# A change to a kernel

A Trainium2 kernel in Tile. Each change is traced through the code before it is run; then its result is given, and at the end why.

## The inputs

From the reference program:

~~~python
kernel_name = 'mk_adj_preln_d2_adj_256_8f8e17'
def setup_inputs(seed: int = 0):
    np.random.seed(seed)
    _w = jnp.asarray
    def _rec_inputs():
        import jax
        import jax.numpy as jnp
        _gk = jax.random.key(seed)
        x = -0.0005207 + 1.001 * jax.random.normal(jax.random.fold_in(_gk, 1), (8, 2048, 256), jnp.float32)
        _w = (1.0 + jnp.arange(2048, dtype=jnp.float32)) ** -0.5
        _w = _w / _w.mean()
        _pij = jnp.clip(0.0078125 * _w[:, None] * _w[None, :], 0.0, 1.0)
        _a = jax.random.uniform(jax.random.fold_in(_gk, 2), (2048, 2048)) < _pij
        adj = _a.astype(jnp.int32)
        return x, adj
    x, adj = _rec_inputs()
    def _L0_gnn_setup():
        import jax, jax.numpy as jnp
        import numpy as np
        import math
        CHUNK = 256
        NUM_HEADS = 4
        EPS = 1e-05
        key = jax.random.key(seed)
        ks = jax.random.split(key, 12)
        B, N, F = (4, 2048, 256)
        x = jax.random.normal(ks[0], (B, N, F), dtype=jnp.float32)
        adj_matrix = jax.random.randint(ks[1], (N, N), 0, 2, dtype=jnp.int32)
        s = 1.0 / math.sqrt(F)
        Wq = jax.random.normal(ks[2], (F, F), dtype=jnp.float32) * s
        bq = jnp.zeros((F,), dtype=jnp.float32)
        Wk = jax.random.normal(ks[3], (F, F), dtype=jnp.float32) * s
        bk = jnp.zeros((F,), dtype=jnp.float32)
        Wv = jax.random.normal(ks[4], (F, F), dtype=jnp.float32) * s
        bv = jnp.zeros((F,), dtype=jnp.float32)
        Wo = jax.random.normal(ks[5], (F, F), dtype=jnp.float32) * s
        bo = jnp.zeros((F,), dtype=jnp.float32)
        gamma = jnp.ones((F,), dtype=jnp.float32)
        beta = jnp.zeros((F,), dtype=jnp.float32)
        return {'x': x, 'adj_matrix': adj_matrix, 'Wq': Wq, 'bq': bq, 'Wk': Wk, 'bk': bk, 'Wv': Wv, 'bv': bv, 'Wo': Wo, 'bo': bo, 'gamma': gamma, 'beta': beta}
    _L0_gnn_all = _L0_gnn_setup()
    _L0_gnn_in = {k: v for k, v in _L0_gnn_all.items() if k in ('Wq', 'bq', 'Wk', 'bk', 'Wv', 'bv', 'Wo', 'bo', 'gamma', 'beta', )}
    del _L0_gnn_all
    def _L1_gnn_setup():
        import jax, jax.numpy as jnp
        import numpy as np
        IN_F = 256
        OUT_F = 256
        ALPHA = 0.01
        NEG_INF = -1000000000.0
        key = jax.random.key(seed)
        k_inp, k_adj, k_W, k_a = jax.random.split(key, 4)
        inp = jax.random.normal(k_inp, (8, 2048, IN_F), dtype=jnp.float32)
        adj = jax.random.randint(k_adj, (2048, 2048), 0, 2, dtype=jnp.int32)
        gain = 1.414
        lim_W = gain * np.sqrt(6.0 / (IN_F + OUT_F))
        W = jax.random.uniform(k_W, (IN_F, OUT_F), minval=-lim_W, maxval=lim_W, dtype=jnp.float32)
        lim_a = gain * np.sqrt(6.0 / (2 * OUT_F + 1))
        a = jax.random.uniform(k_a, (2 * OUT_F, 1), minval=-lim_a, maxval=lim_a, dtype=jnp.float32)
        return {'inp': inp, 'adj': adj, 'W': W, 'a': a}
    _L1_gnn_all = _L1_gnn_setup()
    _L1_gnn_in = {k: v for k, v in _L1_gnn_all.items() if k in ('W', 'a', )}
    del _L1_gnn_all
    return {
        "x": x,
        "adj": adj,
        "L0_gnn_Wq": _L0_gnn_in["Wq"],
        "L0_gnn_bq": _L0_gnn_in["bq"],
        "L0_gnn_Wk": _L0_gnn_in["Wk"],
        "L0_gnn_bk": _L0_gnn_in["bk"],
        "L0_gnn_Wv": _L0_gnn_in["Wv"],
        "L0_gnn_bv": _L0_gnn_in["bv"],
        "L0_gnn_Wo": _L0_gnn_in["Wo"],
        "L0_gnn_bo": _L0_gnn_in["bo"],
        "L0_gnn_gamma": _L0_gnn_in["gamma"],
        "L0_gnn_beta": _L0_gnn_in["beta"],
        "L1_gnn_W": _L1_gnn_in["W"],
        "L1_gnn_a": _L1_gnn_in["a"],
    }
~~~

## The kernel

This version passes the check below.

~~~python
from contextlib import ExitStack
import concourse.bass as bass
import concourse.tile as tile
from concourse import mybir
from concourse.masks import make_identity
from concourse._compat import with_exitstack
F32 = mybir.dt.float32
BF16 = mybir.dt.bfloat16
I32 = mybir.dt.int32
I8 = mybir.dt.int8
AF = mybir.ActivationFunctionType
ALU = mybir.AluOpType
AX = mybir.AxisListType
PSUM = bass.MemoryType.PSUM
P = 128
EPS = 1e-5
HEADS = 4
CHUNK = 256
CLIP = 10.0
SLOPE = 0.01
SHIFT = 30.0
@with_exitstack
def gnn_two_layers(
    ctx: ExitStack,
    tc: tile.TileContext,
    x: bass.AP,
    adj: bass.AP,
    wq: bass.AP,
    bq: bass.AP,
    wk: bass.AP,
    bk: bass.AP,
    wv: bass.AP,
    bv: bass.AP,
    wo: bass.AP,
    bo: bass.AP,
    gamma: bass.AP,
    beta: bass.AP,
    w1: bass.AP,
    a1: bass.AP,
    out: bass.AP,
):
    nc = tc.nc
    B, N, F = x.shape
    FC = F // P
    DH = F // HEADS
    NP = HEADS // 2
    NT = N // P
    NB = 512
    TB = NB // P
    NNB = N // NB
    NCH = N // CHUNK
    KT = CHUNK // P
    SC = float(DH) ** 0.5
    assert F == 256 and DH == 64 and N % NB == 0 and KT == 2
    const = ctx.enter_context(tc.tile_pool(name="const", bufs=1))
    xpool = ctx.enter_context(tc.tile_pool(name="xpool", bufs=2))
    small = ctx.enter_context(tc.tile_pool(name="small", bufs=4))
    ps = ctx.enter_context(tc.tile_pool(name="ps", bufs=2, space=PSUM))
    def ps_s():
        return ps.tile([P, 2, 512], F32, tag="s", name="ps_s")
    def ps_m():
        return ps.tile([P, 512], F32, tag="m", name="ps_m", bufs=4)
    nc.scalar.preload_act_table_set("natural_log_exp_and_others")
    work = ctx.enter_context(tc.tile_pool(name="work", bufs=2, reuse_waits="tile"))
    ident = const.tile([P, P], F32, name="ident")
    make_identity(nc, ident)
    ident_b = const.tile([P, P], BF16, name="ident_b")
    nc.vector.tensor_copy(ident_b, ident)
    neghalf = const.tile([P, TB], F32, name="neghalf")
    nc.gpsimd.memset(neghalf, -0.5)
    negshift = const.tile([P, 1], F32, name="negshift")
    nc.gpsimd.memset(negshift, -SHIFT)
    ones = const.tile([P, DH], F32, name="ones")
    nc.gpsimd.memset(ones, 1.0)
    wqT = const.tile([P, FC, F], F32, name="wqT")
    wkT = const.tile([P, FC, F], F32, name="wkT")
    wvT = const.tile([P, FC, F], F32, name="wvT")
    woT = const.tile([P, FC, F], F32, name="woT")
    w1s = const.tile([P, FC, F + 2], F32, name="w1s")
    bounds = [const.tile([P, NT, NB], I8, name=f"bound{nb}") for nb in range(NNB)]
    lone = const.tile([P, NT], F32, name="lone")
    missing = const.tile([P, NT, 2], F32, name="missing")
    g = const.tile([P, NT, F + 1], F32, name="g")
    nc.gpsimd.memset(g[:, :, F:F + 1], 1.0)
    def row(src):
        return bass.AP(tensor=src.tensor, offset=src.offset, ap=[[0, P], [1, F]])
    def row_bcast(src, name):
        t = const.tile([P, F], F32, name=name)
        nc.sync.dma_start(t, row(src))
        return t
    def column(src, name):
        t = const.tile([P, FC], F32, name=name)
        nc.sync.dma_start(t, src.rearrange("(c p) -> p c", p=P))
        return t
    def load_x(b, nb, tag, bufs):
        t = xpool.tile([P, TB, F], F32, tag=tag, name=tag, bufs=bufs)
        nc.sync.dma_start(t, x[b, nb * NB:(nb + 1) * NB, :].rearrange("(t p) f -> p t f", p=P))
        return t
    def hn_tile(name="hn"):
        return work.tile([P, 2, F], F32, tag="hn", name=name, bufs=5)
    def first(piece):
        piece.first = True
        return piece
    def load_weight(w):
        raw = hn_tile("raw")
        nc.sync.dma_start(raw, w.rearrange("(c p) f -> p c f", p=P))
        return raw
    def turn_weight(raw, wT):
        pt = ps_m()
        for di in range(FC):
            for do in range(FC):
                k = di * FC + do
                nc.tensor.transpose(pt[:, k * P:(k + 1) * P], raw[:, do, di * P:(di + 1) * P], ident)
        nc.vector.tensor_copy(wT.rearrange("p c f -> p (c f)"), pt)
    HALF = N // 2
    def load_rows(t, half):
        rows = xpool.tile([P, HALF], I32, tag="x", name="rows", bufs=NNB)
        nc.sync.dma_start(rows, adj[t * P:(t + 1) * P, half * HALF:(half + 1) * HALF])
        return rows
    def missing_of(rows, t, half):
        z = work.tile([P, HALF], BF16, tag="hn", name="z", bufs=5)
        nc.vector.tensor_scalar(
            z, rows, 0.0, 0.0, op0=ALU.is_equal, op1=ALU.add, accum_out=missing[:, t, half:half + 1]
        )
        return z
    def turn_missing(z):
        pt = ps.tile([P, 8, P], BF16, tag="m", name="ps_z", bufs=4)
        for k in range(8):
            nc.tensor.transpose(pt[:, k, :], z[:, k * P:(k + 1) * P], ident_b)
        return pt
    def keep_bounds(pt, t, half):
        nc.scalar.activation(
            bounds[t // TB][:, half * 8:(half + 1) * 8, (t % TB) * P:(t % TB + 1) * P], pt, AF.Copy,
            scale=-2.0 * CLIP * SC, bias=CLIP * SC,
        )
    def find_lone():
        nc.vector.tensor_reduce(lone, missing, AX.X, ALU.add)
        nc.vector.tensor_scalar(lone, lone, float(N), None, op0=ALU.is_equal)
    def adjacency(t0):
        got = {}
        parts = [(t0 + i, half) for i in range(TB) for half in range(2)]
        def load(i):
            got[i] = load_rows(*parts[i])
        def find(i):
            got[i] = missing_of(got[i], *parts[i])
        def turn(i):
            got[i] = turn_missing(got[i])
        def keep(i):
            keep_bounds(got.pop(i), *parts[i])
        todo = {}
        for i in range(len(parts)):
            for at, piece in ((2 * i - 4, load), (2 * i, find), (2 * i, turn)):
                todo.setdefault(at, []).append(lambda piece=piece, i=i: piece(i))
            todo.setdefault(2 * i + 1, []).append(first(lambda i=i: keep(i)))
        return todo
    def norm_stats(t4, mv, tiles):
        for t in tiles:
            stats = small.tile([P, 6], F32, tag="stats", name="stats")
            nc.vector.bn_stats(stats, t4[:, t, :])
            nc.vector.bn_aggr(mv[:, t, :], stats)
    def norm_power(mv, rn):
        ve = small.tile([P, TB], F32, tag="ve", name="ve", bufs=2)
        nc.vector.tensor_scalar_add(ve, mv[:, :, 1], EPS)
        nc.gpsimd.tensor_tensor(rn[:, 0, :], ve, neghalf, op=ALU.pow)
    def norm_shift(mv, rn):
        nc.vector.scalar_tensor_tensor(
            rn[:, 1, :], mv[:, :, 0], -1.0, rn[:, 0, :], op0=ALU.mult, op1=ALU.mult
        )
    def norm_tiles(tag, bufs):
        mv = small.tile([P, TB, 2], F32, tag="mv", name="mv")
        rn = small.tile([P, 2, TB], F32, tag=tag, name=tag, bufs=bufs)
        return mv, rn
    def normed(t4, rn, t2):
        hn = hn_tile()
        for i in range(2):
            t = 2 * t2 + i
            nc.scalar.activation(
                hn[:, i, :], t4[:, t, :], AF.Relu, bias=rn[:, 1, t:t + 1], scale=rn[:, 0, t:t + 1]
            )
        return hn
    def transposed(hns, c):
        pt = ps_m()
        for t in range(TB):
            nc.tensor.transpose(pt[:, t * P:(t + 1) * P], hns[t // 2][:, t % 2, c * P:(c + 1) * P], ident)
        return pt
    class Projection:
        def __init__(self, b):
            self.b = b
            self.q = self.k = self.v = None
            self.x, self.mv, self.rn, self.hns, self.hT = {}, {}, {}, {}, {}
        def load(self, nb):
            self.x[nb] = load_x(self.b, nb, "xp", 2)
        def stats(self, nb, tiles):
            if tiles[0] == 0:
                self.mv[nb], self.rn[nb] = norm_tiles("krn", 2 * NNB)
            norm_stats(self.x[nb], self.mv[nb], tiles)
            if tiles[-1] == TB - 1:
                norm_power(self.mv[nb], self.rn[nb])
        def shift(self, nb):
            norm_shift(self.mv[nb], self.rn[nb])
        def norm(self, nb, t2):
            self.hns.setdefault(nb, []).append(normed(self.x[nb], self.rn[nb], t2))
        def turn(self, nb, c):
            if c == 0:
                self.hT[nb] = work.tile([P, FC, NB], F32, tag="hT", name="hT")
            pt = transposed(self.hns[nb], c)
            if c == 0:
                nc.vector.tensor_copy(self.hT[nb][:, 0, :], pt)
            else:
                nc.scalar.activation(self.hT[nb][:, 1, :], pt, AF.Copy)
        def tiles(self):
            self.q = [work.tile([P, N], F32, tag=f"q{i}", name=f"q{i}", bufs=1) for i in range(NP)]
            self.k = [work.tile([P, N], F32, tag=f"k{i}", name=f"k{i}", bufs=1) for i in range(NP)]
        def qk(self, nb):
            cols = slice(nb * NB, (nb + 1) * NB)
            for w, b_c, dst in ((wqT, bq_c, self.q), (wkT, bk_c, self.k)):
                for do in range(FC):
                    pp = ps_m()
                    for di in range(FC):
                        nc.tensor.matmul(
                            pp, w[:, di, do * P:(do + 1) * P], self.hT[nb][:, di, :],
                            start=di == 0, stop=di == FC - 1,
                        )
                    nc.scalar.activation(dst[do][:, cols], pp, AF.Identity, bias=b_c[:, do:do + 1])
        def values(self, nb):
            if self.v is None:
                self.v = work.tile([P, NT, F], F32, tag="v", name="v", bufs=1)
            for t2 in range(TB // 2):
                pp = ps_m()
                for i in range(2):
                    t = 2 * t2 + i
                    for di in range(FC):
                        nc.tensor.matmul(
                            pp[:, i * F:(i + 1) * F], self.hT[nb][:, di, t * P:(t + 1) * P], wvT[:, di, :],
                            start=di == 0, stop=di == FC - 1,
                        )
                t0 = nb * TB + 2 * t2
                nc.vector.tensor_tensor(
                    self.v[:, t0:t0 + 2, :], pp.rearrange("p (i f) -> p i f", i=2),
                    bv_r[:, None, :].to_broadcast([P, 2, F]), op=ALU.add,
                )
    class Attention:
        STEPS = [(nb, p, j) for nb in range(NNB) for p in range(NP) for j in range(NCH)]
        def __init__(self, proj):
            self.q, self.k, self.v = proj.q, proj.k, proj.v
            self.es, self.both, self.num, self.rz, self.ctxT = {}, {}, {}, {}, {}
        def front(self, n):
            nb, p, j = self.STEPS[n]
            ss = []
            for kt in range(KT):
                mt = j * KT + kt
                s = ps_s()
                for i in range(2):
                    nc.tensor.matmul(
                        s[:, i, :], self.k[p][i * DH:(i + 1) * DH, mt * P:(mt + 1) * P],
                        self.q[p][i * DH:(i + 1) * DH, nb * NB:(nb + 1) * NB], start=True, stop=True,
                    )
                ss.append(s)
            es = self.es[n] = []
            for kt in range(KT):
                mt = j * KT + kt
                e = work.tile([P, 2, NB], F32, tag="e", name="e", bufs=6)
                nc.vector.scalar_tensor_tensor(
                    e, ss[kt], -CLIP * SC, bounds[nb][:, mt, :][:, None, :].to_broadcast([P, 2, NB]),
                    op0=ALU.max, op1=ALU.min,
                )
                nc.scalar.activation(e, e, AF.Exp, scale=1.0 / SC)
                es.append(e)
            both = self.both[n] = work.tile([P, 2, NB], F32, tag="both", name="both")
            nc.gpsimd.tensor_tensor(both, es[0], es[1], op=ALU.add)
        def back(self, n):
            nb, p, j = self.STEPS[n]
            es, both = self.es.pop(n), self.both.pop(n)
            num = self.num[n] = ps_m()
            for kt in range(KT):
                for i in range(2):
                    h = 2 * p + i
                    nc.tensor.matmul(
                        num[i * DH:(i + 1) * DH, :], self.v[:, j * KT + kt, h * DH:(h + 1) * DH],
                        es[kt][:, i, :], start=kt == 0, stop=kt == KT - 1,
                    )
            total = ps_m()
            for i in range(2):
                nc.tensor.matmul(total[i * DH:(i + 1) * DH, :], ones, both[:, i, :], start=True, stop=True)
            rz = self.rz[n] = work.tile([P, NB], F32, tag="rz", name="rz", bufs=3)
            nc.scalar.activation(rz, total, AF.Ln)
            nc.scalar.activation(rz, rz, AF.Exp, scale=-1.0)
        def close(self, n):
            nb, p, j = self.STEPS[n]
            num, rz = self.num.pop(n), self.rz.pop(n)
            if (p, j) == (0, 0):
                self.ctxT[nb] = work.tile([P, NP, NB], F32, tag="ctx", name="ctxT")
            dst = self.ctxT[nb][:, p, :]
            if j == 0:
                nc.vector.tensor_tensor(dst, num, rz, op=ALU.mult)
            else:
                nc.vector.tensor_tensor(rz, num, rz, op=ALU.mult)
                nc.gpsimd.tensor_tensor(dst, dst, rz, op=ALU.add)
    class Between:
        def __init__(self, nb, proj, attention, sd, sums):
            self.nb, self.proj, self.attention, self.sd, self.sums = nb, proj, attention, sd, sums
            self.hn0, self.pp, self.hns = {}, {}, []
        def load(self):
            self.x4 = load_x(self.proj.b, self.nb, "x", NNB)
        def residual(self, t2):
            self.hn0[t2] = normed(self.x4, self.proj.rn[self.nb], t2)
        def output(self, t2):
            ctxT = self.attention.ctxT[self.nb]
            pp = self.pp[t2] = ps_m()
            for i in range(2):
                t = 2 * t2 + i
                for c in range(FC):
                    nc.tensor.matmul(
                        pp[:, i * F:(i + 1) * F], ctxT[:, c, t * P:(t + 1) * P], woT[:, c, :],
                        start=c == 0, stop=c == FC - 1,
                    )
        def take(self, t2):
            if t2 == 0:
                self.o4 = work.tile([P, TB, F], F32, tag="o4", name="o4", bufs=1)
                self.mv, self.rn = norm_tiles("rn", 4)
            nc.vector.tensor_tensor(
                self.o4[:, 2 * t2:2 * t2 + 2, :], self.pp[t2].rearrange("p (i f) -> p i f", i=2),
                self.hn0[t2], op=ALU.add,
            )
        def bias(self):
            nc.vector.tensor_tensor(
                self.o4, self.o4, bo_r[:, None, :].to_broadcast([P, TB, F]), op=ALU.add
            )
        def stats(self, tiles):
            norm_stats(self.o4, self.mv, tiles)
            if tiles[-1] == TB - 1:
                norm_power(self.mv, self.rn)
        def shift(self):
            norm_shift(self.mv, self.rn)
        def scaled(self):
            for t in range(TB):
                o = self.o4[:, t, :]
                nc.scalar.activation(
                    o, o, AF.Identity, bias=self.rn[:, 1, t:t + 1], scale=self.rn[:, 0, t:t + 1]
                )
        def gamma(self):
            nc.vector.tensor_tensor(
                self.o4, self.o4, gamma_r[:, None, :].to_broadcast([P, TB, F]), op=ALU.mult
            )
        def beta(self):
            nc.vector.tensor_tensor(
                self.o4, self.o4, beta_r[:, None, :].to_broadcast([P, TB, F]), op=ALU.add
            )
        def add(self):
            nc.gpsimd.tensor_tensor(self.x4, self.x4, self.o4, op=ALU.add)
        def stats1(self, tiles):
            if tiles[0] == 0:
                self.mv1, self.rn1 = norm_tiles("rn", 4)
            norm_stats(self.x4, self.mv1, tiles)
            if tiles[-1] == TB - 1:
                norm_power(self.mv1, self.rn1)
        def shift1(self):
            norm_shift(self.mv1, self.rn1)
        def norm1(self, t2):
            self.hns.append(normed(self.x4, self.rn1, t2))
        def turn1(self, c):
            self.pt = transposed(self.hns, c)
        def keep1(self, c):
            if c == 0:
                self.hT = work.tile([P, FC, NB], F32, tag="hT", name="hT")
            nc.scalar.activation(
                self.hT[:, c, :], self.pt, AF.Copy, accum_out=self.sums[:, self.nb, c:c + 1]
            )
        def values(self, t):
            pp = self.pp[t] = ps_m()
            for di in range(FC):
                nc.tensor.matmul(
                    pp[:, 0:F + 2], self.hT[:, di, t * P:(t + 1) * P], w1s[:, di, :],
                    start=di == 0, stop=di == FC - 1,
                )
        def keep(self, t):
            pp = self.pp[t]
            at = self.nb * TB + t
            nc.scalar.activation(g[:, at, 0:F], pp[:, 0:F], AF.Copy)
            nc.vector.tensor_copy(self.sd[:, :, at], pp[:, F:F + 2])
        def beside(self):
            return {
                0: [self.load],
                2: [lambda: self.residual(0), lambda: self.output(0)],
                3: [lambda: self.take(0), lambda: self.residual(1), lambda: self.output(1)],
                4: [lambda: self.take(1)],
                5: [self.bias],
                6: [lambda: self.stats(range(0, 2))],
                7: [lambda: self.stats(range(2, 4))],
                8: [self.shift, self.scaled],
                9: [self.gamma],
                10: [self.beta, self.add],
                11: [lambda: self.stats1(range(0, 2))],
                12: [lambda: self.stats1(range(2, 4))],
                13: [self.shift1, lambda: self.norm1(0), lambda: self.norm1(1)],
                14: [lambda: self.turn1(0)],
                15: [lambda: self.keep1(0), lambda: self.turn1(1)],
                16: [lambda: self.keep1(1), lambda: self.values(0)],
                17: [lambda: self.keep(0), lambda: self.values(1)],
                18: [lambda: self.keep(1), lambda: self.values(2)],
                19: [lambda: self.keep(2), lambda: self.values(3)],
                20: [lambda: self.keep(3)],
            }
    class Layer1:
        def __init__(self, b, xs, sd, sums):
            self.b, self.xs, self.sd, self.sums = b, xs, sd, sums
            self.src = {}
        def mean(self):
            hsum = small.tile([P, FC], F32, tag="hsum", name="hsum", bufs=1)
            nc.vector.tensor_reduce(hsum, self.sums.rearrange("p n c -> p c n"), AX.X, ALU.add)
            pm = ps_m()[:, 0:F]
            for c in range(FC):
                nc.tensor.matmul(
                    pm, hsum[:, c:c + 1].to_broadcast([P, P]), w1s[:, c, 0:F], start=c == 0, stop=c == FC - 1
                )
            self.average = work.tile([P, F], F32, tag="mean", name="mean", bufs=1)
            nc.scalar.activation(self.average, pm, AF.Relu, scale=1.0 / N)
        def targets(self):
            self.cd = small.tile([P, 2, NT], F32, tag="cd", name="cd", bufs=2)
            nc.scalar.activation(self.cd[:, 0, :], self.sd[:, 1, :], AF.Exp)
            nc.scalar.activation(self.cd[:, 1, :], self.sd[:, 1, :], AF.Exp, scale=SLOPE, bias=negshift)
        def sources(self, nb):
            pt = ps_m() if nb < 2 or nb % 2 else ps_s()[:, 0, :]
            for i in range(TB):
                t = TB * nb + i
                nc.tensor.transpose(
                    pt[:, i * P:(i + 1) * P], self.sd[:, 0, t:t + 1].to_broadcast([P, P]), ident
                )
            self.src[nb] = work.tile([P, NB], F32, tag="hn", name="src", bufs=5)
            nc.scalar.activation(self.src[nb], pt, AF.Exp, scale=1.0 - SLOPE, bias=negshift)
        def weights(self, nb, j2):
            w = work.tile([P, 2, NB], F32, tag="e", name="w", bufs=6)
            for i in range(2):
                j = 2 * j2 + i
                nc.vector.tensor_scalar(
                    w[:, i, :], self.src[nb], self.cd[:, 0, j:j + 1], self.cd[:, 1, j:j + 1],
                    op0=ALU.mult, op1=ALU.max,
                )
            nc.vector.scalar_tensor_tensor(
                w, bounds[nb][:, 2 * j2:2 * j2 + 2, :], 0.0, w, op0=ALU.is_gt, op1=ALU.mult
            )
            return w
        def accumulators(self, nb):
            if nb % 2 == 0:
                return [a[:, i, :] for a in (ps_s(), ps_s()) for i in range(2)]
            return [ps_m() for _ in range(TB)]
        def products(self, accs, w, j2):
            for i in range(2):
                j = 2 * j2 + i
                for t in range(TB):
                    nc.tensor.matmul(
                        accs[t][:, 0:F + 1], w[:, i, t * P:(t + 1) * P], g[:, j, :],
                        start=j == 0, stop=j == NT - 1,
                    )
        def finish(self, nb, accs):
            x4 = self.xs[nb]
            for t in range(TB):
                acc = accs[t]
                rz = small.tile([P, 1], F32, tag="rz1", name="rz1")
                nc.vector.tensor_scalar(rz, acc[:, F:F + 1], 1e-37, None, op0=ALU.max)
                nc.vector.reciprocal(rz, rz)
                r = work.tile([P, F], F32, tag="r", name="r")
                nc.scalar.activation(r, acc[:, 0:F], AF.Relu, scale=rz)
                nc.vector.scalar_tensor_tensor(
                    r, self.average, lone[:, nb * TB + t:nb * TB + t + 1], r, op0=ALU.mult, op1=ALU.add
                )
                nc.gpsimd.tensor_tensor(x4[:, t, :], x4[:, t, :], r, op=ALU.add)
            nc.sync.dma_start(out[self.b, nb * NB:(nb + 1) * NB, :].rearrange("(t p) f -> p t f", p=P), x4)
    E = mybir.EngineType
    ctx.enter_context(tc.manual_schedule(engines={E.PE, E.DVE, E.Activation, E.Pool}))
    STEPS = len(Attention.STEPS)
    PER = STEPS // NNB
    proj = Projection(0)
    raws = {}
    proj.load(0)
    for name, w in (("q", wq), ("k", wk), ("v", wv)):
        raws[name] = load_weight(w)
    bq_c = column(bq, "bq_c")
    bk_c = column(bk, "bk_c")
    bv_r = row_bcast(bv, "bv_r")
    proj.load(1)
    nearest = [(t, half) for t in range(TB) for half in range(2)]
    rows = {i: load_rows(*nearest[i]) for i in range(4)}
    proj.stats(0, range(TB))
    for name, wT in (("q", wqT), ("k", wkT), ("v", wvT)):
        turn_weight(raws[name], wT)
    proj.shift(0)
    proj.norm(0, 0)
    proj.norm(0, 1)
    proj.turn(0, 0)
    proj.turn(0, 1)
    proj.tiles()
    bo_r = row_bcast(bo, "bo_r")
    gamma_r = row_bcast(gamma, "gamma_r")
    beta_r = row_bcast(beta, "beta_r")
    for nb in range(NNB):
        if nb + 1 < NNB:
            proj.stats(nb + 1, range(TB))
            proj.shift(nb + 1)
            proj.norm(nb + 1, 0)
            proj.norm(nb + 1, 1)
        for i in (2 * nb, 2 * nb + 1):
            pt = turn_missing(missing_of(rows.pop(i), *nearest[i]))
            keep_bounds(pt, *nearest[i])
            if i + 4 < len(nearest):
                rows[i + 4] = load_rows(*nearest[i + 4])
        proj.qk(nb)
        if nb + 1 < NNB:
            proj.turn(nb + 1, 0)
            proj.turn(nb + 1, 1)
        if nb + 2 < NNB:
            proj.load(nb + 2)
        proj.values(nb)
    def layer1_weight():
        nc.sync.dma_start(w1s[:, :, 0:F], w1.rearrange("(c p) f -> p c f", p=P))
    def layer1_vector(i):
        a_r = work.tile([P, F], F32, tag="r", name="a_r")
        nc.sync.dma_start(a_r, row(a1[i * F:(i + 1) * F, 0]))
        prod = hn_tile("prod")
        for c in range(FC):
            nc.vector.scalar_tensor_tensor(
                prod[:, c, :], w1s[:, c, 0:F], 1.0, a_r, op0=ALU.mult, op1=ALU.mult,
                accum_out=w1s[:, c, F + i:F + i + 1],
            )
    once = {
        1: [lambda: raws.update(o=load_weight(wo)), layer1_weight],
        4: [lambda: turn_weight(raws["o"], woT)],
        5: [lambda: layer1_vector(0)],
        6: [lambda: layer1_vector(1)],
        NNB * PER - PER: [find_lone],
    }
    for nb in range(1, NNB):
        for at, pieces in adjacency(nb * TB).items():
            once.setdefault(max((nb - 1) * PER + at, 0), []).extend(pieces)
    for piece in once.pop(0):
        piece()
    att = Attention(proj)
    att.front(0)
    for b in range(B):
        sd = small.tile([P, 2, NT], F32, tag="sd", name="sd", bufs=2)
        sums = small.tile([P, NNB, FC], F32, tag="sums", name="sums", bufs=2)
        blocks = [Between(nb, proj, att, sd, sums) for nb in range(NNB)]
        last = blocks[NNB - 1]
        ahead = Projection(b + 1) if b + 1 < B else None
        todo = {}
        def at(n, *pieces):
            todo.setdefault(n, []).extend(pieces)
        for nb in range(NNB - 1):
            for n, pieces in blocks[nb].beside().items():
                at((nb + 1) * PER + n, *pieces)
        if b == 0:
            for n, pieces in once.items():
                at(n, *pieces)
        at(STEPS - 6, last.load)
        at(STEPS, lambda: last.residual(0), lambda: last.residual(1))
        if ahead:
            for nb in range(NNB):
                start = 2 + PER * nb - (nb > 0)
                if nb == 0:
                    ahead.load(0)
                else:
                    at(start - 8, lambda nb=nb: ahead.load(nb))
                at(start, lambda nb=nb: ahead.stats(nb, range(0, 2)))
                at(start + 1, lambda nb=nb: ahead.stats(nb, range(2, 4)))
                at(start + 2, lambda nb=nb: ahead.shift(nb))
            at(STEPS - 11, lambda: ahead.load(0))
            at(STEPS - 10, lambda: ahead.load(1))
            at(STEPS - 5, lambda: ahead.norm(0, 0))
            at(STEPS - 4, lambda: ahead.norm(0, 1))
            at(STEPS - 3, lambda: ahead.turn(0, 0))
            at(STEPS - 2, lambda: ahead.turn(0, 1))
        for n in range(1, STEPS + 1):
            pieces = todo.pop(n, [])
            for piece in pieces:
                if hasattr(piece, "first"):
                    piece()
            if n < STEPS:
                att.front(n)
            att.back(n - 1)
            if n >= 2:
                att.close(n - 2)
            for piece in pieces:
                if not hasattr(piece, "first"):
                    piece()
        late = [piece for n in sorted(todo) for piece in todo[n]]
        def some(k):
            for _ in range(min(k, len(late))):
                late.pop(0)()
        att.close(STEPS - 1)
        if ahead:
            ahead.norm(1, 0)
            ahead.norm(1, 1)
            ahead.tiles()
            some(2)
            ahead.qk(0)
        some(2)
        last.output(0)
        last.output(1)
        last.take(0)
        last.take(1)
        last.bias()
        last.stats(range(TB))
        some(2)
        if ahead:
            ahead.load(2)
            ahead.turn(1, 0)
            ahead.turn(1, 1)
            ahead.values(0)
        last.shift()
        last.scaled()
        last.gamma()
        last.beta()
        last.add()
        some(len(late))
        if ahead:
            ahead.norm(2, 0)
            ahead.norm(2, 1)
            ahead.load(3)
            ahead.qk(1)
        last.stats1(range(TB))
        last.shift1()
        if ahead:
            ahead.turn(2, 0)
            ahead.turn(2, 1)
            ahead.values(1)
        last.norm1(0)
        last.norm1(1)
        if ahead:
            ahead.norm(3, 0)
            ahead.norm(3, 1)
            ahead.qk(2)
        last.turn1(0)
        last.keep1(0)
        last.turn1(1)
        last.keep1(1)
        if ahead:
            ahead.values(2)
            ahead.turn(3, 0)
            ahead.turn(3, 1)
        for t in range(TB):
            last.values(t)
            last.keep(t)
        one = Layer1(b, [blk.x4 for blk in blocks], sd, sums)
        if ahead:
            ahead.qk(3)
        one.targets()
        one.sources(0)
        one.sources(1)
        if ahead:
            ahead.values(3)
        one.mean()
        pieces = [(nb, j2) for nb in range(NNB) for j2 in range(NT // 2)]
        ws, accs, done = {}, {}, None
        for i in range(2):
            ws[i] = one.weights(*pieces[i])
        for i, (nb, j2) in enumerate(pieces):
            if i + 2 < len(pieces):
                ws[i + 2] = one.weights(*pieces[i + 2])
            if j2 == 0:
                accs[nb] = one.accumulators(nb)
            if j2 == 2 and nb + 1 < NNB and nb + 1 not in one.src:
                one.sources(nb + 1)
            one.products(accs[nb], ws.pop(i), j2)
            if j2 == 1 and nb > 0:
                one.finish(nb - 1, accs.pop(nb - 1))
            if ahead and i == len(pieces) - 3:
                proj = ahead
                att = Attention(proj)
                att.front(0)
        one.finish(NNB - 1, accs.pop(NNB - 1))
_INS = [
    "x", "adj", "L0_gnn_Wq", "L0_gnn_bq", "L0_gnn_Wk", "L0_gnn_bk", "L0_gnn_Wv", "L0_gnn_bv",
    "L0_gnn_Wo", "L0_gnn_bo", "L0_gnn_gamma", "L0_gnn_beta", "L1_gnn_W", "L1_gnn_a",
]
def kernel(**inputs):
    import numpy as _np
    import concourse.bacc as _bacc
    import concourse.tile as _tile
    from concourse import mybir as _mybir
    from concourse.bass_utils import run_bass_kernel_spmd as _run
    nc = _bacc.Bacc("TRN2", target_bir_lowering=False, num_devices=1)
    arrays, args = {}, []
    for name in _INS:
        a = _np.ascontiguousarray(inputs[name])
        arrays[f"in_{name}_dram"] = a
        args.append(nc.dram_tensor(f"in_{name}_dram", a.shape, _mybir.dt.from_np(a.dtype), kind="ExternalInput").ap())
    shape = tuple(arrays["in_x_dram"].shape)
    args.append(nc.dram_tensor("out_0_dram", shape, F32, kind="ExternalOutput").ap())
    with _tile.TileContext(nc) as tc:
        gnn_two_layers(tc, *args)
    r = _run(nc, [arrays], core_ids=[0])
    return r.results[0]["out_0_dram"]
~~~

## The check

Each version is built for the chip and then run in the instruction-level simulator with its race detector on. The run must end, and the outputs must be finite and agree with the reference within bounds. A version can fail by a data race, a semaphore race, a deadlock, NaN or inf, wrong values, a read of memory that it has not written, or a refusal by the build. The simulator fills memory that was never written with NaN and refuses most reads of bytes that still belong to an earlier tile. Tile gives a tile its slot at its first write; tiles of one tag take their slots in the order in which the code first writes them, while other ready work may be reordered; a deadlock over slots is found when the kernel is built.

## Change 1, to the kernel above

~~~diff
--- before.py
+++ after.py
@@ -58,8 +58,17 @@
     ps = ctx.enter_context(tc.tile_pool(name="ps", bufs=2, space=PSUM))
     def ps_s():
         return ps.tile([P, 2, 512], F32, tag="s", name="ps_s")
+    def ps_n():
+        return ps.tile([P, 512], F32, tag="n", name="ps_n")
+    def ps_t():
+        return ps.tile([P, 512], F32, tag="t", name="ps_t")
+    turn_about = [False, 0]
     def ps_m():
-        return ps.tile([P, 512], F32, tag="m", name="ps_m", bufs=4)
+        if turn_about[0]:
+            turn_about[1] += 1
+            if turn_about[1] % 2:
+                return ps_n()
+        return ps_t()
     nc.scalar.preload_act_table_set("natural_log_exp_and_others")
     work = ctx.enter_context(tc.tile_pool(name="work", bufs=2, reuse_waits="tile"))
     ident = const.tile([P, P], F32, name="ident")
@@ -124,7 +133,7 @@
         )
         return z
     def turn_missing(z):
-        pt = ps.tile([P, 8, P], BF16, tag="m", name="ps_z", bufs=4)
+        pt = ps.tile([P, 8, P], BF16, tag="t", name="ps_z")
         for k in range(8):
             nc.tensor.transpose(pt[:, k, :], z[:, k * P:(k + 1) * P], ident_b)
         return pt
@@ -239,63 +248,135 @@
                     self.v[:, t0:t0 + 2, :], pp.rearrange("p (i f) -> p i f", i=2),
                     bv_r[:, None, :].to_broadcast([P, 2, F]), op=ALU.add,
                 )
+    def waits_for(after, before):
+        tc.add_manual_dep(
+            after.ins, before.ins.name,
+            mybir.DependencyInfo(mybir.DependencyClass.Sync, mybir.DependencyReason.DATA),
+            reason="both write one bank of PSUM",
+        )
     class Attention:
         STEPS = [(nb, p, j) for nb in range(NNB) for p in range(NP) for j in range(NCH)]
         def __init__(self, proj):
             self.q, self.k, self.v = proj.q, proj.k, proj.v
-            self.es, self.both, self.num, self.rz, self.ctxT = {}, {}, {}, {}, {}
-        def front(self, n):
+            self.s, self.e, self.both, self.num, self.total, self.rz, self.ctxT = ({} for _ in range(7))
+        def logits(self, n, i, kt):
             nb, p, j = self.STEPS[n]
-            ss = []
-            for kt in range(KT):
-                mt = j * KT + kt
-                s = ps_s()
+            rows = slice(i * DH, (i + 1) * DH)
+            for c in range(2):
+                at = (j * KT + kt) * P + c * DH
+                nc.tensor.matmul(
+                    self.s[n][i][c * DH:(c + 1) * DH, kt, :], self.k[p][rows, at:at + DH],
+                    self.q[p][rows, nb * NB:(nb + 1) * NB], start=True, stop=True,
+                )
+        def values(self, n, half, kt, start=False, stop=False):
+            nb, p, j = self.STEPS[n]
+            rows = slice(half * DH, (half + 1) * DH)
+            made = []
+            for i in range(2):
+                h = 2 * p + i
+                made.append(nc.tensor.matmul(
+                    self.num[n][i * DH:(i + 1) * DH, :], self.v[rows, j * KT + kt, h * DH:(h + 1) * DH],
+                    self.e[n][rows, i * KT + kt, :], start=start, stop=stop,
+                ))
+            return made
+        def sums(self, n, half, start=False, stop=False):
+            rows = slice(half * DH, (half + 1) * DH)
+            return [
+                nc.tensor.matmul(
+                    self.total[n][i * DH:(i + 1) * DH, :], ones[rows, :], self.both[n][rows, i, :],
+                    start=start, stop=stop,
+                )
+                for i in range(2)
+            ]
+        def products(self, n, m):
+            if n is not None:
+                self.s[n] = [ps_s() for _ in range(2)]
+            if m is not None:
+                self.num[m] = ps_n()
+            if n is not None and m is not None:
+                self.logits(n, 0, 0)
+                self.values(m, 1, 0, start=True)
+                self.logits(n, 0, 1)
+                upper = self.values(m, 1, 1)
+                self.total[m] = ps_t()
+                lower_sums = self.sums(m, 0, start=True)
+                self.logits(n, 1, 0)
+                lower = self.values(m, 0, 0)
+                self.logits(n, 1, 1)
+                self.values(m, 0, 1, stop=True)
+                upper_sums = self.sums(m, 1, stop=True)
+                for i in range(2):
+                    waits_for(lower[i], upper[i])
+                    waits_for(upper_sums[i], lower_sums[i])
+            elif n is not None:
+                for kt in range(KT):
+                    for i in range(2):
+                        self.logits(n, i, kt)
+            elif m is not None:
+                nb, p, j = self.STEPS[m]
+                for kt in range(KT):
+                    for i in range(2):
+                        h = 2 * p + i
+                        nc.tensor.matmul(
+                            self.num[m][i * DH:(i + 1) * DH, :],
+                            self.v[:, j * KT + kt, h * DH:(h + 1) * DH], self.e[m][:, i * KT + kt, :],
+                            start=kt == 0, stop=kt == KT - 1,
+                        )
+                self.total[m] = ps_t()
                 for i in range(2):
                     nc.tensor.matmul(
-                        s[:, i, :], self.k[p][i * DH:(i + 1) * DH, mt * P:(mt + 1) * P],
-                        self.q[p][i * DH:(i + 1) * DH, nb * NB:(nb + 1) * NB], start=True, stop=True,
+                        self.total[m][i * DH:(i + 1) * DH, :], ones, self.both[m][:, i, :],
+                        start=True, stop=True,
                     )
-                ss.append(s)
-            es = self.es[n] = []
-            for kt in range(KT):
-                mt = j * KT + kt
-                e = work.tile([P, 2, NB], F32, tag="e", name="e", bufs=6)
-                nc.vector.scalar_tensor_tensor(
-                    e, ss[kt], -CLIP * SC, bounds[nb][:, mt, :][:, None, :].to_broadcast([P, 2, NB]),
-                    op0=ALU.max, op1=ALU.min,
-                )
-                nc.scalar.activation(e, e, AF.Exp, scale=1.0 / SC)
-                es.append(e)
-            both = self.both[n] = work.tile([P, 2, NB], F32, tag="both", name="both")
-            nc.gpsimd.tensor_tensor(both, es[0], es[1], op=ALU.add)
-        def back(self, n):
+        def exponentials(self, n, i):
             nb, p, j = self.STEPS[n]
-            es, both = self.es.pop(n), self.both.pop(n)
-            num = self.num[n] = ps_m()
-            for kt in range(KT):
-                for i in range(2):
-                    h = 2 * p + i
-                    nc.tensor.matmul(
-                        num[i * DH:(i + 1) * DH, :], self.v[:, j * KT + kt, h * DH:(h + 1) * DH],
-                        es[kt][:, i, :], start=kt == 0, stop=kt == KT - 1,
-                    )
-            total = ps_m()
-            for i in range(2):
-                nc.tensor.matmul(total[i * DH:(i + 1) * DH, :], ones, both[:, i, :], start=True, stop=True)
+            if i == 0:
+                self.e[n] = work.tile([P, 2 * KT, NB], F32, tag="e", name="e", bufs=3)
+            e = self.e[n][:, i * KT:(i + 1) * KT, :]
+            nc.vector.scalar_tensor_tensor(
+                e, self.s[n][i], -CLIP * SC, bounds[nb][:, j * KT:(j + 1) * KT, :], op0=ALU.max, op1=ALU.min
+            )
+            nc.scalar.activation(e, e, AF.Exp, scale=1.0 / SC)
+        def add(self, n):
+            self.both[n] = work.tile([P, 2, NB], F32, tag="both", name="both")
+            e = self.e[n].rearrange("p (i k) q -> p k i q", k=KT)
+            nc.gpsimd.tensor_tensor(self.both[n], e[:, 0], e[:, 1], op=ALU.add)
+        def invert(self, n):
             rz = self.rz[n] = work.tile([P, NB], F32, tag="rz", name="rz", bufs=3)
-            nc.scalar.activation(rz, total, AF.Ln)
+            nc.scalar.activation(rz, self.total.pop(n), AF.Ln)
             nc.scalar.activation(rz, rz, AF.Exp, scale=-1.0)
-        def close(self, n):
+            del self.e[n], self.both[n]
+        def scale(self, n):
             nb, p, j = self.STEPS[n]
-            num, rz = self.num.pop(n), self.rz.pop(n)
+            num, rz = self.num.pop(n), self.rz[n]
             if (p, j) == (0, 0):
                 self.ctxT[nb] = work.tile([P, NP, NB], F32, tag="ctx", name="ctxT")
-            dst = self.ctxT[nb][:, p, :]
-            if j == 0:
-                nc.vector.tensor_tensor(dst, num, rz, op=ALU.mult)
-            else:
-                nc.vector.tensor_tensor(rz, num, rz, op=ALU.mult)
+            dst = self.ctxT[nb][:, p, :] if j == 0 else rz
+            nc.vector.tensor_tensor(dst, num, rz, op=ALU.mult)
+        def gather(self, n):
+            nb, p, j = self.STEPS[n]
+            rz = self.rz.pop(n)
+            if j > 0:
+                dst = self.ctxT[nb][:, p, :]
                 nc.gpsimd.tensor_tensor(dst, dst, rz, op=ALU.add)
+        def period(self, n):
+            steps = len(self.STEPS)
+            front = n if n < steps else None
+            back = n - 2 if 0 <= n - 2 < steps else None
+            close = n - 3 if 0 <= n - 3 < steps else None
+            self.products(front, back)
+            if close is not None:
+                self.scale(close)
+            if front is not None:
+                self.exponentials(front, 0)
+            if 0 <= n - 1 < steps:
+                self.add(n - 1)
+            if back is not None:
+                self.invert(back)
+            if front is not None:
+                self.exponentials(front, 1)
+            if close is not None:
+                self.gather(close)
     class Between:
         def __init__(self, nb, proj, attention, sd, sums):
             self.nb, self.proj, self.attention, self.sd, self.sums = nb, proj, attention, sd, sums
@@ -344,7 +425,7 @@
             )
         def beta(self):
             nc.vector.tensor_tensor(
-                self.o4, self.o4, beta_r[:, None, :].to_broadcast([P, TB, F]), op=ALU.add
+                self.x4, self.x4, beta_r[:, None, :].to_broadcast([P, TB, F]), op=ALU.add
             )
         def add(self):
             nc.gpsimd.tensor_tensor(self.x4, self.x4, self.o4, op=ALU.add)
@@ -381,25 +462,24 @@
         def beside(self):
             return {
                 0: [self.load],
-                2: [lambda: self.residual(0), lambda: self.output(0)],
-                3: [lambda: self.take(0), lambda: self.residual(1), lambda: self.output(1)],
-                4: [lambda: self.take(1)],
-                5: [self.bias],
-                6: [lambda: self.stats(range(0, 2))],
-                7: [lambda: self.stats(range(2, 4))],
-                8: [self.shift, self.scaled],
-                9: [self.gamma],
-                10: [self.beta, self.add],
+                3: [lambda: self.residual(0), lambda: self.output(0)],
+                4: [first(lambda: self.take(0)), lambda: self.residual(1), lambda: self.output(1)],
+                5: [first(lambda: self.take(1))],
+                6: [self.bias],
+                7: [lambda: self.stats(range(0, 2))],
+                8: [lambda: self.stats(range(2, 4))],
+                9: [self.shift, self.scaled, self.beta],
+                10: [self.gamma, self.add],
                 11: [lambda: self.stats1(range(0, 2))],
                 12: [lambda: self.stats1(range(2, 4))],
                 13: [self.shift1, lambda: self.norm1(0), lambda: self.norm1(1)],
                 14: [lambda: self.turn1(0)],
-                15: [lambda: self.keep1(0), lambda: self.turn1(1)],
-                16: [lambda: self.keep1(1), lambda: self.values(0)],
-                17: [lambda: self.keep(0), lambda: self.values(1)],
-                18: [lambda: self.keep(1), lambda: self.values(2)],
-                19: [lambda: self.keep(2), lambda: self.values(3)],
-                20: [lambda: self.keep(3)],
+                15: [first(lambda: self.keep1(0)), lambda: self.turn1(1)],
+                16: [first(lambda: self.keep1(1)), lambda: self.values(0)],
+                17: [first(lambda: self.keep(0)), lambda: self.values(1)],
+                18: [first(lambda: self.keep(1)), lambda: self.values(2)],
+                19: [first(lambda: self.keep(2)), lambda: self.values(3)],
+                20: [first(lambda: self.keep(3))],
             }
     class Layer1:
         def __init__(self, b, xs, sd, sums):
@@ -428,25 +508,27 @@
                 )
             self.src[nb] = work.tile([P, NB], F32, tag="hn", name="src", bufs=5)
             nc.scalar.activation(self.src[nb], pt, AF.Exp, scale=1.0 - SLOPE, bias=negshift)
-        def weights(self, nb, j2):
-            w = work.tile([P, 2, NB], F32, tag="e", name="w", bufs=6)
-            for i in range(2):
-                j = 2 * j2 + i
+        def weights(self, nb, j4):
+            w = work.tile([P, 4, NB], F32, tag="e", name="w", bufs=3)
+            for i in range(4):
+                j = 4 * j4 + i
                 nc.vector.tensor_scalar(
                     w[:, i, :], self.src[nb], self.cd[:, 0, j:j + 1], self.cd[:, 1, j:j + 1],
                     op0=ALU.mult, op1=ALU.max,
                 )
-            nc.vector.scalar_tensor_tensor(
-                w, bounds[nb][:, 2 * j2:2 * j2 + 2, :], 0.0, w, op0=ALU.is_gt, op1=ALU.mult
-            )
+                if i % 2:
+                    two = w[:, i - 1:i + 1, :]
+                    nc.vector.scalar_tensor_tensor(
+                        two, bounds[nb][:, j - 1:j + 1, :], 0.0, two, op0=ALU.is_gt, op1=ALU.mult
+                    )
             return w
         def accumulators(self, nb):
             if nb % 2 == 0:
                 return [a[:, i, :] for a in (ps_s(), ps_s()) for i in range(2)]
-            return [ps_m() for _ in range(TB)]
-        def products(self, accs, w, j2):
-            for i in range(2):
-                j = 2 * j2 + i
+            return [ps_n(), ps_t(), ps_n(), ps_t()]
+        def products(self, accs, w, j4):
+            for i in range(4):
+                j = 4 * j4 + i
                 for t in range(TB):
                     nc.tensor.matmul(
                         accs[t][:, 0:F + 1], w[:, i, t * P:(t + 1) * P], g[:, j, :],
@@ -471,6 +553,7 @@
     STEPS = len(Attention.STEPS)
     PER = STEPS // NNB
     proj = Projection(0)
+    turn_about[0] = True
     raws = {}
     proj.load(0)
     for name, w in (("q", wq), ("k", wk), ("v", wv)):
@@ -535,7 +618,8 @@
     for piece in once.pop(0):
         piece()
     att = Attention(proj)
-    att.front(0)
+    att.period(0)
+    att.period(1)
     for b in range(B):
         sd = small.tile([P, 2, NT], F32, tag="sd", name="sd", bufs=2)
         sums = small.tile([P, NNB, FC], F32, tag="sums", name="sums", bufs=2)
@@ -569,16 +653,18 @@
             at(STEPS - 4, lambda: ahead.norm(0, 1))
             at(STEPS - 3, lambda: ahead.turn(0, 0))
             at(STEPS - 2, lambda: ahead.turn(0, 1))
-        for n in range(1, STEPS + 1):
+            at(STEPS, ahead.tiles, lambda: ahead.norm(1, 0), lambda: ahead.norm(1, 1), lambda: ahead.qk(0))
+        turn_about[0] = False
+        for n in sorted(todo):
+            if n < 2:
+                for piece in todo.pop(n):
+                    piece()
+        for n in range(2, STEPS + 2):
             pieces = todo.pop(n, [])
             for piece in pieces:
                 if hasattr(piece, "first"):
                     piece()
-            if n < STEPS:
-                att.front(n)
-            att.back(n - 1)
-            if n >= 2:
-                att.close(n - 2)
+            att.period(n)
             for piece in pieces:
                 if not hasattr(piece, "first"):
                     piece()
@@ -586,13 +672,8 @@
         def some(k):
             for _ in range(min(k, len(late))):
                 late.pop(0)()
-        att.close(STEPS - 1)
-        if ahead:
-            ahead.norm(1, 0)
-            ahead.norm(1, 1)
-            ahead.tiles()
-            some(2)
-            ahead.qk(0)
+        turn_about[0] = True
+        att.period(STEPS + 2)
         some(2)
         last.output(0)
         last.output(1)
@@ -649,24 +730,24 @@
         if ahead:
             ahead.values(3)
         one.mean()
-        pieces = [(nb, j2) for nb in range(NNB) for j2 in range(NT // 2)]
-        ws, accs, done = {}, {}, None
-        for i in range(2):
-            ws[i] = one.weights(*pieces[i])
-        for i, (nb, j2) in enumerate(pieces):
-            if i + 2 < len(pieces):
-                ws[i + 2] = one.weights(*pieces[i + 2])
-            if j2 == 0:
+        pieces = [(nb, j4) for nb in range(NNB) for j4 in range(NT // 4)]
+        ws, accs = {0: one.weights(0, 0)}, {}
+        for i, (nb, j4) in enumerate(pieces):
+            if i + 1 < len(pieces):
+                ws[i + 1] = one.weights(*pieces[i + 1])
+            if j4 == 0:
                 accs[nb] = one.accumulators(nb)
-            if j2 == 2 and nb + 1 < NNB and nb + 1 not in one.src:
+            if j4 == 1 and nb + 1 < NNB and nb + 1 not in one.src:
                 one.sources(nb + 1)
-            one.products(accs[nb], ws.pop(i), j2)
-            if j2 == 1 and nb > 0:
+            one.products(accs[nb], ws.pop(i), j4)
+            if j4 == 0 and nb > 0:
                 one.finish(nb - 1, accs.pop(nb - 1))
             if ahead and i == len(pieces) - 3:
                 proj = ahead
                 att = Attention(proj)
-                att.front(0)
+                att.period(0)
+            if ahead and i == len(pieces) - 2:
+                att.period(1)
         one.finish(NNB - 1, accs.pop(NNB - 1))
 _INS = [
     "x", "adj", "L0_gnn_Wq", "L0_gnn_bq", "L0_gnn_Wk", "L0_gnn_bk", "L0_gnn_Wv", "L0_gnn_bv",
~~~

### Trace

1. Hunks in order.
- PSUM tag "m" (4 slots) is replaced by "n" and "t", each with the pool's `bufs=2`; `ps_m` alternates n/t while `turn_about[0]` is true, otherwise it gives t.
- `turn_missing`: `ps_z` moves to tag "t".
- `Attention` is rewritten: 64x64 tiled matmuls, `waits_for` edges, `e` is [P,4,512] with bufs 3, `num` in "n", `total` in "t", and `period(n)` has front n, add n-1, back n-2, close n-3.
- `beta` is added to `x4` instead of `o4`.
- `beside`: pieces shift, PSUM readers are marked `first`.
- `weights`/`products` handle four key tiles; odd accumulators are n,t,n,t.
- `turn_about` on in the preamble; `period(0)`, `period(1)` before the loop.
- Main loop runs n = 2..65; `ahead.tiles`, `norm(1,·)`, `qk(0)` move to step 64; `period(66)` follows.
- Layer 1 loop: 16 pieces, `period(0)` at i=13, `period(1)` at i=14.

2. Space. PSUM: "s" 2x2 banks, n 2, t 2, total 8 as before. `ps_z` is 8x128x2 B = 2 KiB, one bank. Tag "e": 3x8 KiB equals the former 6x4 KiB.

3. Values of the new attention. `logits(n,i,kt)` writes `s[n][i][c*64:(c+1)*64, kt, :]` from keys `at = (j*2+kt)*128 + c*64`, so partition equals key within tile mt. `bounds[nb][:, j*KT:(j+1)*KT, :]` matches the [P,2,512] layout. `e` index is `i*KT+kt`; `rearrange("p (i k) q -> p k i q")` gives `both[:, i, :]` as the sum over kt. `values` covers halves 1 and 0 for both kt; `sums` covers both halves. The two `start=True` matmuls in `num` write partitions 0-63 and 64-127, different quadrants, so neither clears the other's bits. The later three per head accumulate. `residual(1)` reads `x4` at step 4 and `beta` writes it at step 9, so x + beta + o*gamma is the same sum.

4. Row tiles in one bank: can two row tiles write one bank and quadrant together? The Trainium skill, "PSUM — Partial Sum Buffer", says different row tiles cannot access one bank at once and software must synchronise them.
- `s[n][i]`: written only from rows i*64.., one row tile per tile.
- `num[m]`: order is values(1,0), values(1,1)=upper, values(0,0)=lower, values(0,1). `waits_for(lower[i], upper[i])` is a Sync edge per column half. The Trainium skill, "TensorE: Matmul & The Clock Gate", states that matmuls start and end in program order, so values(1,0) ends before upper, and values(0,1) starts after lower. lower[0] against upper[1] shares the bank on other quadrants (0-1 against 2-3), which the collision rule by bank and quadrant leaves apart.
- `total[m]`: `waits_for(upper_sums[i], lower_sums[i])` is the same construction.
- Slot reuse between tiles is ordered by the release of the earlier tile.

5. Tag "n" in the loop. `num[m]` is written in period m+2 and read by `scale` in period m+3. `num[m]` needs `scale(m-2)` from period m+1, earlier in program order. Closed.

6. Tag "t" in the loop. `total[n-2]` is written and read by `invert` within period n. One more tile may stay across a period. Offsets for Between: output(0) at 3, take(0) first at 4; output(1) at 4, take(1) first at 5; turn1 at 14 and 15, values at 16-19, each read first one step later. Adjacency for b=0 turns at even offsets 0..14 and keeps first at the next odd one. At offset 4, output(1) and `ps_z` fill both slots after `total` is freed; both readers are `first` at 5, before `products`. At 14, turn1(0) plus `ps_z`, both read first at 15. At 15, turn1(1); at 16, keep1(1) first, then values(0) plus the next `ps_z`. Step 4 `turn_weight` is read at once. Never three held.

7. Steps 61-65 and late pieces. Block 2 has base 48: turn1(0) at 62 then `ahead.turn(0,1)` (self-contained); turn1(1) at 63; keep1(1) first at 64. After period(64) the order is values(0) [held], residuals, `ahead.tiles`, norms, `qk(0)`, whose four tiles use the other slot, each read by its activation. keep(0) is first at 65, values(1) held. `late` is keep(1), values(2), keep(2), values(3), keep(3). period(66) scales `num[63]`; `some(2)` frees values(1). Is a held values tile met by two more tiles of its tag? The parity is fixed: the preamble makes 43 calls (3+2+12+12+8+6 minus none = turn_weight 3, turn 8, qk 16, values 8 = 35), so the next count is 36, giving t. values(2) t, output(0) n, output(1) t; both outputs are then taken. Under the other parity n holds two and t one. Both fit. values(3) is held over turn, turn, values, values, each freed by its own reader.

8. Early `ahead.tiles` at step 64. q and k have bufs 1; their last reader is `logits(63)` in period 63, before `qk(0)`. `v` is last read in period 65; `ahead.values(0)` comes later. `hT` (2 slots): block 2's tile is first written by keep1(0) at 63, `ahead.hT[0]` at 61, block 1's was freed at 52 or before (values(3) at 32+19=51). `ahead.hT[1]` in `turn(1,0)` needs one free: block 2's is released by values(3), issued in the preceding `some(2)`. That holds.

9. Tag "hn" (5 slots). At 59-60 ahead norm(0,·) two tiles, freed at 62; block 2 norm1 two at 61, freed at 63. At 64: two residuals and two ahead norms, four live. Residuals are freed by `last.take`, norm(1,·) by turn(1,·) before norm(2,·). For b=0, `z` ends at step 46.

10. Tags "e", "both", "rz", "ctx". `e[n]` needs `e[n-3]`, last read in period n-1. `both[n-1]` needs `both[n-3]`, read by sums in period n-1. `rz` lives one period. `ctxT[nb]` is complete at gather in period base+2, and output(0) is at offset 3; for the last block period(66) precedes `last.output`. `xp` loads at step 2+16-1-8=9 are unchanged.

11. Layer 1 loop. `sources(2)` at nb=1, j4=1 uses `ps_s`: `accs[0]` was finished at nb=1, j4=0, so a slot is free; it is read before `accs[2]`. `sources(3)` at nb=2, j4=1 uses `ps_m`, after finish(1). `accs[1]` takes all four n/t slots after `mean` and `ahead.values(3)` have been read. At i=13: w13, w14 exist, then `e[0]` is third; "s" was freed by finish(2) at i=12. At i=14: w15 takes w13's slot, products(14) run, `e[1]` takes w14's slot, and `s[1]` waits on exponentials(0), issued at i=13. `add(0)` reads `e[0]`. `e[2]` needs w15 or `e[0]`, both read earlier. `num[0]` needs `accs[3]`, freed by the final finish before the next batch's period(2). With b=0, `bounds[0]` is complete before period(0) and period(1), and `bounds[1]` by step 15 first, before front 16.

12. Weighing. Step 7's count is 35 calls; both parities fit, so nothing rests on it. No slot cycle, unwritten read or wrong index was found. The riskiest new access is the pair of row-tile writes into `num` and `total`, closed by the two `waits_for` lines on the same quadrants, with the other column half on different quadrants. The forecast is a pass, with a PSUM bank conflict as the remaining risk.

Verdict before the run: it passes the check (chance of passing: 66 in 100).

### Result

The version failed with a data race.

~~~text
PsumBankConflict: PSUM bank conflict (core 0): PE WRITE(ps_n_579) and the earlier PE WRITE(ps_n_579) both use PSUM bank 0, partitions 0-31, and nothing orders them: the earlier instruction is PE instruction #275 and engine PE is only synchronized with PE instructions through #268. PSUM collision: two Tensor Engine matmuls from different row tiles (stationary operands at SBUF partitions 64 and 0, tiling mode 64x64) write the same PSUM bank quadrant (partitions 0-63 and 0-63) without ordering. The PE array runs different row tiles of one tiling mode concurrently; on trn2 this is NRT error 1004 (PSUM_COLLISION) at 4 or more fp32 columns per matmul and silently wrong sums at 1-2 columns.
Prior Instruction I-586 :  PE Matmult out=[dt.float32@ps_n_579_set:[[512, 64], [1, 512]]] in=[dt.float32@e_547_set+131584:[[2048, 64], [1, 512]], dt.float32@v_271_set+262400:[[4096, 64], [1, 64]]] start_tensor_calc=False stop_tensor_calc=False tile_size=(64, 64) tile_position=(64, 0) 
Current Instruction I-593 :  PE Matmult out=[dt.float32@ps_n_579_set:[[512, 64], [1, 512]]] in=[dt.float32@e_547_set:[[2048, 64], [1, 512]], dt.float32@v_271_set:[[4096, 64], [1, 64]]] start_tensor_calc=False stop_tensor_calc=False tile_size=(64, 64) tile_position=(0, 0) 
~~~

## Trying a fix

The message pairs I-586, PE instruction #275, with I-593 in `ps_n_579`. The e offset 131584 is 64*2048+512, so I-586 is `upper[0]` at row 64; I-593 is `lower[0]` at row 0. Both write partitions 0-63. PE is synchronized only through #268: two logits, two values and two logits lie between, so #268 ends the period before. The new edge `waits_for(lower[i], upper[i])` joins exactly this pair, yet evidently left no wait. Step 4 trusted it. The edge on `upper_sums` and `lower_sums` has the same slip. A repair that keeps both row tiles in one bank and quadrant must supply a completion wait or an explicit drain between them. A VectorE read of `num` and of `total` does: it waits for the first row tile, and the second row tile's write waits for the read. No spare PSUM bank permits separate tiles.

~~~diff
--- before.py
+++ after.py
@@ -249,10 +249,7 @@
                     bv_r[:, None, :].to_broadcast([P, 2, F]), op=ALU.add,
                 )
-    def waits_for(after, before):
-        tc.add_manual_dep(
-            after.ins, before.ins.name,
-            mybir.DependencyInfo(mybir.DependencyClass.Sync, mybir.DependencyReason.DATA),
-            reason="both write one bank of PSUM",
-        )
+    def settle(acc):
+        early = small.tile([P, 1], F32, tag="rz1", name="early")
+        nc.vector.tensor_copy(early, acc[:, 0:1])
     class Attention:
         STEPS = [(nb, p, j) for nb in range(NNB) for p in range(NP) for j in range(NCH)]
@@ -298,15 +295,14 @@
                 self.values(m, 1, 0, start=True)
                 self.logits(n, 0, 1)
-                upper = self.values(m, 1, 1)
+                self.values(m, 1, 1)
+                settle(self.num[m])
                 self.total[m] = ps_t()
-                lower_sums = self.sums(m, 0, start=True)
+                self.sums(m, 0, start=True)
+                settle(self.total[m])
                 self.logits(n, 1, 0)
-                lower = self.values(m, 0, 0)
+                self.values(m, 0, 0)
                 self.logits(n, 1, 1)
                 self.values(m, 0, 1, stop=True)
-                upper_sums = self.sums(m, 1, stop=True)
-                for i in range(2):
-                    waits_for(lower[i], upper[i])
-                    waits_for(upper_sums[i], lower_sums[i])
+                self.sums(m, 1, stop=True)
             elif n is not None:
                 for kt in range(KT):
~~~

Each `settle` reads all 128 partitions of one column, so both column halves of the first row tile must finish before either half of the second starts. Both halves are already written, so no NaN is read. The tag `rz1` already has four [P, 1] slots, so no space is added. The waits follow program order and close no cycle. The remaining risks are reading an accumulation group before its `stop`, and a later fault hidden by this one. Chance of passing: 77 in 100.

The patched version stopped with an error in the simulator.

~~~text
RuntimeError: Attempt to read from psum tensor ps_n_579 but that data is in the middle of an accumulation group. 
~~~

### A second try, on top of the first

The run shows that the patch fell short: its read was refused before `lower` ran, so the first cause is neither refuted nor confirmed. `settle(self.num[m])` reads `ps_n_579` after `values(m, 1, 1)`, whose `stop` is False; only `values(m, 0, 1, stop=True)` closes that group. `settle(self.total[m])` would meet the same refusal. The wait has to come from a closed group that PE finishes later. `logits(n, 0, 1)` is closed by itself, with `start` and `stop` both True. Issued after both first row tiles, it completes after them. VectorE then copies one column of `s[n][0]` into `s[n][1]`; `logits(n, 1, 0)` overwrites that column, so PE waits for the copy before the second row tiles.

~~~diff
--- before.py
+++ after.py
@@ -249,7 +249,4 @@
                     bv_r[:, None, :].to_broadcast([P, 2, F]), op=ALU.add,
                 )
-    def settle(acc):
-        early = small.tile([P, 1], F32, tag="rz1", name="early")
-        nc.vector.tensor_copy(early, acc[:, 0:1])
     class Attention:
         STEPS = [(nb, p, j) for nb in range(NNB) for p in range(NP) for j in range(NCH)]
@@ -294,10 +291,9 @@
                 self.logits(n, 0, 0)
                 self.values(m, 1, 0, start=True)
-                self.logits(n, 0, 1)
                 self.values(m, 1, 1)
-                settle(self.num[m])
                 self.total[m] = ps_t()
                 self.sums(m, 0, start=True)
-                settle(self.total[m])
+                self.logits(n, 0, 1)
+                nc.vector.tensor_copy(self.s[n][1][:, 0, 0:1], self.s[n][0][:, 1, 0:1])
                 self.logits(n, 1, 0)
                 self.values(m, 0, 0)
~~~

The copy spans 128 partitions, so it waits for both column halves of `logits(n, 0, 1)`, and matmuls complete in program order. `logits(n, 1, 0)` must then wait for the copy, and `lower` and `upper_sums` follow on PE. No open group is read, and the copied column is overwritten with `start=True`. No tile is added; `s[n][1]` still follows `s[n][0]` in first writes. The risks are that completion order is not credited across row tiles, or a later hidden fault. Chance of passing: 77 in 100.

The patched version passed the check.

The run confirms that a wait through VectorE between the row tiles satisfies the check; the patched version was not run on a chip. The patch cures the fault: the second row tiles of `num` and `total` both follow the copy. The `total` pair was not tested alone. That the wait "has to come from a closed group" holds only for a read in the simulator, which refused the open one; hardware allows a synchronised read in the middle of a group. It gives up part of the interleaving, since `logits(n, 0, 1)` now follows the first row tiles, and `logits(n, 1, 0)`, which had no conflict, waits too.

## Why change 1 failed

Tile gives two TensorE instructions on one bank of one tile queue order only, so the edge left no wait.

The rule comes from the message and from the Trainium skill, "PSUM — Partial Sum Buffer": different row tiles of one tiling mode writing one bank and quadrant need software synchronisation. On the chip the fault would appear whenever the two writes overlap in time.

The earlier kernel contracted all 128 rows into `num` and `total`, and gave each row tile its own bank, `s[:, i, :]`.

The trace in hindsight. Step 4 found the place and closed it wrongly: "`waits_for(lower[i], upper[i])` is a Sync edge per column half." It assumed that the class `Sync` yields a completion wait. The printed `values` and `sums` return `nc.tensor.matmul` instructions, so both ends were on one engine.

Without that wait, the program order that step 4 cited does not keep the writes apart. The TensorE page that step 4 names also shows row tiles starting in order about 4 ns apart and running together. The patched version uses that order of completion, but adds a wait on another engine, which holds back the second row tiles. "The same construction" for `total` repeats the error, and step 12 rested the pass on "closed by the two `waits_for` lines".

Step 7's "43 calls" is false; 3 + 8 + 16 + 8 = 35, as step 12 has it.

To carry over. When a change makes matmuls from different row tiles of one tiling mode write one PSUM bank and quadrant, check that the ordering between them is a real completion wait or an explicit drain. A manual edge with both ends on TensorE gave none here, while a dependency through another engine, taken from a closed accumulation group, passed the check.
